# A change to a kernel

A Trainium2 kernel in raw Bass. Each change is traced through the code before it is run; then its result is given, and at the end why.

## The inputs

From the reference program:

~~~python
kernel_name = 'mk_gnn_resnorm_d2_gnn_r32_d7b6f4'
~~~

The reference program's inputs, by name, type and shape:

~~~text
x: float32 [3125, 64]
src: int32 [100000]
dst: int32 [100000]
edge_attr_16: float32 [100000, 16]
L0_gnn_W_att: float32 [64, 16]
L0_gnn_W_i: float32 [64, 64]
L0_gnn_b_i: float32 [64]
L0_gnn_W_j: float32 [64, 64]
L0_gnn_b_j: float32 [64]
L0_gnn_W_v: float32 [64, 64]
L0_gnn_b_v: float32 [64]
L0_gnn_res_dense_W: float32 [3, 64, 64]
L0_gnn_res_dense_b: float32 [3, 64]
L0_gnn_res_res_W: float32 [3, 64, 64]
L0_gnn_res_res_b: float32 [3, 64]
L0_gnn_gate: float32 [64]
L1_gnn_l1_wq: float32 [64, 128]
L1_gnn_l1_bq: float32 [128]
L1_gnn_l1_wk: float32 [64, 128]
L1_gnn_l1_bk: float32 [128]
L1_gnn_l1_wv: float32 [64, 128]
L1_gnn_l1_bv: float32 [128]
L1_gnn_l1_ws: float32 [64, 64]
L1_gnn_l1_bs: float32 [64]
L1_gnn_l2_wq: float32 [64, 128]
L1_gnn_l2_bq: float32 [128]
L1_gnn_l2_wk: float32 [64, 128]
L1_gnn_l2_bk: float32 [128]
L1_gnn_l2_wv: float32 [64, 128]
L1_gnn_l2_bv: float32 [128]
L1_gnn_l2_ws: float32 [64, 64]
L1_gnn_l2_bs: float32 [64]
~~~

## The kernel

This version passes the check below. Parts that the changes do not touch are left out, as marked.

~~~python
from contextlib import ExitStack
import concourse.bass as bass
from concourse import mybir
N = 3125
E = 100000
F = 64
R = 16
P = 125
NT = N // P
G = 8
EP = 128
EJ = -(-E // (EP * 2 * G)) * 2 * G
NG = EJ // G
SHORT = E // EP
LONGS = E - EP * SHORT
TAILG = SHORT // G
assert SHORT + 1 <= EJ and TAILG == NG - 1 and LONGS % 16 == 0
HALF = (NT + 1) // 2
HC = HALF * P
LC = HC // 5
CH = 7
LOADS = 2 * 7 + 2
BLK = 4
MW = 112
D = BLK * MW
ND = CH * D
ON = ND // MW
QN = 5
QUINTS = NT // QN
SLOTS = 28
CBUFS = 3
LEAD = 3
BANKS = 6
EMPTY = 2.0 ** -60
GAP_SCALE = 4.09
GAP_BIAS = -97.2
assert SLOTS == NT + LEAD
assert ND >= N and D <= 512 and MW <= P
FILLS = 50
EARLY_FILLS = 8
FILL = -(-(N * ND + 2 * EP) // (128 * FILLS))
HI = 5
LO = N // HI
LOW = LO + 7
PIECES = 3
BEHIND = 4
KC = N // 2
KEY0 = KC * (ND + 1)
EARLIER = 4 * EP
SPLIT = P // 16 * 16
BIG = 1e30
FLOOR = -1e20
HEADS = 2
EXP_LN_SET = 6
ATT = CH * NT
def build(nc, x, src, dst, edge_attr, W_att, W_i, b_i, W_j, b_j, W_v, b_v, rd_W, rd_b, rr_W, rr_b, gate,
# ... lines 57 to 61 left out
    ALU = mybir.AluOpType
    ACT = mybir.ActivationFunctionType
    AX = mybir.AxisListType.X
    layers = [(wq1, bq1, wk1, bk1, wv1, bv1, ws1, bs1), (wq2, bq2, wk2, bk2, wv2, bv2, ws2, bs2)]
    xj_dram = nc.dram_tensor("xj_rows", [N, F], f32, kind="Internal").ap()
    cnt_dram = nc.dram_tensor("edge_counts", [128 * FILLS * FILL, 1], f32, kind="Internal").ap()
# ... lines 68 to 70 left out
    with ctx:
        ctx.enter_context(nc.allow_non_contiguous_dma(reason="short bias columns"))
        def sb(name, cols, dt=f32):
            return ctx.enter_context(nc.sbuf_tensor(name, [128, cols], dt))
        sems = {}
        def sem(name):
            if name not in sems:
                sems[name] = ctx.enter_context(nc.semaphore(name))
            return sems[name]
        T = sb("scores", SLOTS * HEADS * D)
        XH = sb("nodes_and_gaps", QN * D + ON * F)
# ... lines 82 to 89 left out
        CL = sb("counts_and_logs", CBUFS * QN * D)
        WL = sb("layer_weights", 128 + 128 + 128 + 64)
        BR = sb("bias_rows", 2 * 128 + 64)
        BC = sb("bias_columns", 19)
# ... lines 94 to 99 left out
        PS = ctx.enter_context(nc.psum_tensor("PS", [128, 8, 512], f32))
        def grid(t, a, off=0, b=None, parts=128):
            return t[0:parts, off:off + a * b].rearrange("p (a b) -> p a b", b=b)
        X = CL[0:P, 2000:2000 + (NT + 1) * F].rearrange("p (j h f) -> p j h f", h=2, f=F)
        X1 = X1t[0:P, 0:NT * F].rearrange("p (t f) -> p t f", f=F)
        H = Ht[0:P, 0:NT * F].rearrange("p (t f) -> p t f", f=F)
        BD = grid(SKt, 9, 0, 128)
        BDraw = grid(T, 9, 0, 128)
        xT2 = CL[:, 4600:4600 + HC]
        M = kTt[:, 0:HC]
        Z = qTt[:, 0:HC]
        LG = Vt[:, 0:HC]
        XA = hTt[:, 0:HC]
        XJ = T[:, 1200:1200 + HC]
# ... lines 114 to 116 left out
        def take(n):
            at[0] += n
            return at[0] - n
        def taken(n):
            o = take(n)
            return T[:, o:o + n]
        def taken16(n, dt):
            return taken((n + 1) // 2).bitcast(dt)
# ... lines 125 to 152 left out
        def col(n):
            sc[0] += n
            assert sc[0] <= 192
            return small[:, sc[0] - n:sc[0]]
# ... lines 157 to 166 left out
        AGG = X
        Ts = T[0:P, :].rearrange("p (s h d) -> p s h d", s=SLOTS, h=HEADS)
        RM, MB = (t[0:P, :].rearrange("p (h d) -> p h d", h=HEADS) for t in (Rt, MBt))
        RP = PS[0:P, 6:8, 0:D]
        C5 = [CL[0:P, r * QN * D:(r + 1) * QN * D].rearrange("p (t d) -> p t d", t=QN) for r in range(CBUFS)]
        qT, kT = qTt[:, :], kTt[:, :]
        V = Vt[0:P, :].rearrange("p (t h c) -> p t h c", t=NT, h=HEADS)
        mrow = small[0:MW, 192:192 + BLK * HEADS]
        G5 = [XH[0:P, r * QN * D // 2:(r + 1) * QN * D // 2].bitcast(bf16).rearrange("p (t d) -> p t d", t=QN) for r in range(2)]
        DN, AOn = SKt[:, 0:D], SKt[:, D:2 * D]
        rec = DN
        minus = identk
        o = 2 * D
        head_of = SKt[:, o:o + 128]
        halves = SKt[:, o + 128:o + 192]
        ones = SKt[0:P, o + 192:o + 224]
        O = Ht[0:MW, :].rearrange("p (t f) -> p t f", t=ON)
# ... lines 184 to 187 left out
        def rows_of(l):
            return slice(F * l, F * l + F)
        def wq_(l):
            return WL[rows_of(l), 0:128]
        def wk_(l):
            return WL[rows_of(l), 128:256]
        def wv_(l):
            return WL[rows_of(l), 256:384]
        def ws_(l):
            return WL[rows_of(l), 384:448]
        skip_and_ws = WL[:, 384:448]
        def h_(l, a, n):
            return hTt[rows_of(l), a:a + n]
        def by_vector(c, i):
            return c == CH - 1 and i % QN in (1, 3, 4)
# ... lines 203 to 212 left out
        block_at = [PS[:, j // 4, (j % 4) * P:(j % 4 + 1) * P] for j in range(HALF)]
        node_at = [PS[0:P, j // 4, (j % 4) * 128:(j % 4 + 1) * 128] for j in range(HALF)]
        score_slot = [PS[0:P, 2 * r:2 * r + 2, 0:D] for r in range(2)]
        AO, DEN = PS[:, 4, 0:D], PS[:, 5, 0:D]
        lin5 = PS[:, 0:5, 0:LC]
        def qk_bank(n):
            return PS[:, n % BANKS, 0:D]
        def product(stage, a):
            return PS[:, (5 * stage + a) % 8, 0:LC]
        def cols(v, a):
            return v[:, a * LC:(a + 1) * LC]
        def five(v):
            return v.rearrange("p (a b) -> p a b", a=5)
        def edge_parts(a):
            cut = LONGS * (SHORT + 1)
            return [(slice(0, LONGS), SHORT + 1, a[0:cut]), (slice(LONGS, EP), SHORT, a[cut:E])]
        def load_features(eng, g, u):
            for q, width, rows in edge_parts(edge_attr):
                v = rows.rearrange("(p j) r -> p (j r)", p=q.stop - q.start)
                n = G * R
                if isinstance(g, int) and g == TAILG:
                    n = (width - g * G) * R
                eng.dma_start(f8[u][q, 0:n], v[:, bass.ds(g * (G * R), n)]).then_inc(sem(f"f_loaded{u}"), 16)
        def load_weights(eng, h):
            eng.wait_ge(sem("bd_zeroed"), 1)
            q = slice(64 * h, 64 * h + 64)
            for i, w in enumerate((W_i, W_j, W_v)):
                eng.dma_start(BDraw[q, i, q], w).then_inc(sem("weights_loaded"), 16)
            for i, w in ((3, rd_W), (6, rr_W)):
                eng.dma_start(BDraw[q, i:i + 3, q], w.rearrange("k g f -> g k f")).then_inc(sem("weights_loaded"), 16)
            for i, b in enumerate((b_i, b_j, b_v, gate)):
                eng.dma_start(BC[q, i:i + 1], b.rearrange("(f o) -> f o", o=1)).then_inc(sem("weights_loaded"), 16)
            for i, b in ((4, rd_b), (7, rr_b)):
                eng.dma_start(BC[q, i:i + 3], b.rearrange("k f -> f k")).then_inc(sem("weights_loaded"), 16)
        block = ctx.enter_context(nc.Block())
        @block.sync
        def _(sp):
            xv = x.rearrange("(t p) f -> p t f", p=P)
            for q in (slice(0, SPLIT), slice(SPLIT, P)):
                sp.dma_start(X[q, :, 0, :], xv[q, 0:HALF, :]).then_inc(sem("x_loaded"), 16)
                sp.dma_start(X[q, 0:NT - HALF, 1, :], xv[q, HALF:NT, :]).then_inc(sem("x_loaded"), 16)
            load_weights(sp, 0)
            sp.wait_ge(sem("edges_padded"), 2)
            for a, dest in ((src, src_i), (dst, dst_i)):
                for q, width, keys in edge_parts(a):
                    sp.dma_start(dest[q, 0:width], keys.rearrange("(p j) -> p j", p=q.stop - q.start)
                                 ).then_inc(sem("edges_loaded"), 16)
            sp.dma_start(Watt, W_att).then_inc(sem("watt_loaded"), 16)
            for u in range(2):
                load_features(sp, u, u)
            sp.wait_ge(sem("fills_set"), 1)
            for a in range(FILLS):
                if a == EARLY_FILLS:
                    sp.wait_ge(sem("xj_stored"), 32)
                sp.dma_start(cnt_fills[:, a, :], cfill).then_inc(sem("counts_cleared"), 16)
            for l, (wq, bq, wk, bk, wv, bv, ws, bs) in enumerate(layers):
                for w, dest in ((wq, wq_(l)), (wk, wk_(l)), (wv, wv_(l)), (ws, ws_(l))):
                    sp.dma_start(dest, w).then_inc(sem("layer_weights"), 16)
                for b, i in ((bq, 12 + l), (bk, 14 + l)):
                    sp.dma_start(BC[:, i:i + 1], b.rearrange("(f o) -> f o", o=1)).then_inc(sem("layer_weights"), 16)
                sp.dma_start(BR[:, 128 * l:128 * l + 128], bv.rearrange("(o f) -> o f", o=1).to_broadcast([128, 128])).then_inc(sem("layer_weights"), 16)
            sp.dma_start(BC[F:128, 16:17], layers[0][7].rearrange("(f o) -> f o", o=1)).then_inc(sem("layer_weights"), 16)
            sp.dma_start(BR[:, 256:320], layers[1][7].rearrange("(o f) -> o f", o=1).to_broadcast([128, F])).then_inc(sem("layer_weights"), 16)
            sp.wait_ge(sem("count_added"), 16 * EJ)
            def load(k):
                c, g = k // QUINTS % CH, k % QUINTS
                if k == CBUFS - 1:
                    sp.wait_ge(sem("y_ready"), 5)
                if k >= CBUFS:
                    sp.wait_ge(sem("scored"), QN * (k - CBUFS + 1))
                for q in (slice(0, SPLIT), slice(SPLIT, P)):
                    sp.dma_start(C5[k % CBUFS][q], cnt_rows[q, g * QN:(g + 1) * QN, c * D:(c + 1) * D]).then_inc(sem(f"count_loaded{k % CBUFS}"), 16)
            sp.wait_ge(sem("sum_blocks"), 1)
            for k in range(2 * CH * QUINTS):
                load(k)
            sp.wait_ge(sem("result_ready"), 1)
            full = N // MW
            sp.dma_start(out[0:full * MW, :].rearrange("(t p) f -> p t f", p=MW), O[:, 0:full, :]).then_inc(sem("stored"), 16)
            sp.dma_start(out[full * MW:N, :], O[0:N - full * MW, full, :]).then_inc(sem("stored"), 16)
            sp.wait_ge(sem("stored"), 32)
        @block.gpsimd
        def _(pool):
            nc.gpsimd.memset(BDraw, 0.0).then_inc(sem("bd_zeroed"), 1)
            nc.gpsimd.iota(src_i[:, SHORT:EJ], pattern=[[0, EJ - SHORT]], base=N, channel_multiplier=0).then_inc(sem("edges_padded"), 1)
            nc.gpsimd.memset(T[:, dst_o + SHORT:dst_o + EJ], 0.0).then_inc(sem("edges_padded"), 1)
            nc.gpsimd.memset(ident[:, :], 0.0).then_inc(sem("ident_zeroed"), 1)
            pool.wait_ge(sem("ident_zeroed"), 1)
            nc.gpsimd.affine_select(out=ident[:, :], in_=ident[:, :], compare_op=ALU.not_equal, fill=1.0, base=0,
                                    pattern=[[-1, 128]], channel_multiplier=1).then_inc(sem("ident_ready"), 1)
            nc.gpsimd.memset(Wblk, 0.0).then_inc(sem("wblk_zeroed"), 1)
            nc.gpsimd.memset(cfill, EMPTY).then_inc(sem("fills_set"), 1)
            nc.gpsimd.iota(iota_i, pattern=[[1, LOW]], base=0, channel_multiplier=0).then_inc(sem("iota_set"), 1)
            nc.gpsimd.memset(low, float(EARLIER)).then_inc(sem("low_set"), 1)
            pool.wait_ge(sem("low_set"), 1)
            nc.gpsimd.affine_select(out=low, in_=low, compare_op=ALU.is_gt, fill=1.0, base=EP,
                                    pattern=[[-1, 3 * EP]], channel_multiplier=1).then_inc(sem("low_ready"), 1)
            nc.gpsimd.iota(trash_i, pattern=[[EP, 2]], base=N * ND, channel_multiplier=1).then_inc(sem("trash_iota"), 1)
            def settled():
                pool.sem_inc(sem("pool_waited"), 1)
            def gather(g, u, s):
                pool.indirect_dma_start(gx[u][:, s * F:(s + 1) * F], None, xj_dram,
                                        bass.IndirectOffsetOnAxis(ap=dcur[u][:, s:s + 1], axis=0)
                                        ).then_inc(sem(f"gathered{u}"), 16)
            def scatter(h, s, index, value):
                if s % 2 == 0:
                    pool.wait_ge(sem("count_added"), 16 * G * h + 16 * s)
                    settled()
                pool.indirect_dma_start(cnt_dram, bass.IndirectOffsetOnAxis(ap=index[:, s:s + 1], axis=0),
                                        value[:, s:s + 1], None, compute_op=ALU.add
                                        ).then_inc(sem("count_added"), 16)
            def group(g, u, scatters):
                pool.wait_ge(sem("targets_staged"), g + 1)
                if scatters:
                    pool.wait_ge(sem("counts_staged"), 2 * (g - BEHIND) + 2)
                settled()
                for s in range(0, G, 2):
                    if scatters:
                        for e in range(2):
                            scatter(g - BEHIND, s + e, cidx[u], cnt[u])
                    for e in range(2):
                        gather(g, u, s + e)
            pool.wait_ge(sem("xj_stored"), 32)
            for g in range(BEHIND):
                group(g, g % 2, False)
            pool.wait_ge(sem("counts_cleared"), 16 * FILLS)
            with pool.Fori(BEHIND // 2, NG // 2) as k:
                for u in range(2):
                    group(2 * k + u, u, True)
            pool.wait_ge(sem("indexed"), 2 * NG)
            for h in range(NG - BEHIND, NG):
                for s in range(G):
                    scatter(h, s, cidx_all[:, h * G:(h + 1) * G], cnt_all[:, h * G:(h + 1) * G])
            for l in range(2):
                for c in range(CH):
                    pool.wait_ge(sem("max_spread"), l * CH + c + 1)
                    for i in range(NT):
                        if not by_vector(c, i):
                            t = Ts[:, (l * ATT + c * NT + i) % SLOTS]
                            nc.gpsimd.tensor_tensor(t, t, MB, ALU.subtract).then_inc(sem("shifted"), 1)
        @block.scalar
        def _(act):
            ssp_n, lin_n = [0], [0]
            def load_exp_ln():
                act.add_instruction(mybir.InstLoadActFuncSet(name=nc.get_next_instruction_name(), engine=mybir.EngineType.Activation, act_func_set_id=EXP_LN_SET, ins=[], outs=[]))
            load_exp_ln()
            load_weights(act, 1)
            def ssp(z):
                k = ssp_n[0]
                ssp_n[0] += 1
                act.wait_ge(sem("ssp_done"), k)
                nc.scalar.activation(LG, z, ACT.Abs).then_inc(sem("ssp_abs"), 1)
                act.wait_ge(sem("ssp_abs"), k + 1)
                nc.scalar.activation(LG, LG, ACT.Exp, scale=-1.0).then_inc(sem("ssp_exp"), 1)
                act.wait_ge(sem("ssp_exp"), k + 1)
                nc.scalar.activation(LG, LG, ACT.Ln, scale=0.5, bias=halfc[:, :]).then_inc(sem("ssp_ln"), 1)
            def lin_bias(b):
                lin_n[0] += 1
                act.wait_ge(sem("lin_done"), lin_n[0])
                act.wait_ge(sem("ssp_done"), ssp_n[0])
                nc.scalar.activation(five(Z), lin5, ACT.Identity, bias=BC[:, b:b + 1]).then_inc(sem("lin_used"), 1)
                act.wait_ge(sem("lin_used"), lin_n[0])
            act.wait_ge(sem("x_blocks"), 1)
            nc.scalar.activation(xT2[:, 0:1500].rearrange("p (a b) -> p a b", a=3), pairs[0], ACT.Copy).then_inc(sem("xT_copied"), 1)
            nc.scalar.activation(xT2[:, 1500:HC].rearrange("p (a b) -> p a b", a=1), pairs[1], ACT.Copy).then_inc(sem("xT_copied"), 1)
            act.wait_ge(sem("xT_copied"), 2)
            act.wait_ge(sem("half_set"), 1)
            ssp(xT2)
            act.wait_ge(sem("bd_in_psum"), 1)
            nc.scalar.activation(BD[:, 0:8, :].rearrange("p (a b) c -> p a (b c)", a=2), PS[:, 4:6, :], ACT.Copy).then_inc(sem("bd_ready"), 1)
            nc.scalar.activation(BD[:, 8, :], PS[:, 6, 0:128], ACT.Copy).then_inc(sem("bd_ready"), 1)
            act.wait_ge(sem("watt_in_psum"), 1)
# ... lines 384 to 401 left out
            def copy_fT(g):
                act.wait_ge(sem("fT_in_psum"), g + 1)
                act.wait_ge(sem("g_in_psum"), g)
                nc.scalar.activation(fT, PS[:, 7, 0:EP], ACT.Copy).then_inc(sem("fT_copied"), 1)
            def edge_group(g, last):
                act.wait_ge(sem("messages"), g + 1)
                nc.scalar.activation(pieces[:, 0, :], msg, ACT.Copy).then_inc(sem("piece1"), 1)
                act.wait_ge(sem("left1"), g + 1)
                nc.scalar.activation(pieces[:, 1, :], left, ACT.Copy).then_inc(sem("piece2"), 1)
                if not last:
                    copy_fT(g + 1)
# ... lines 413 to 425 left out
            for k in range(4):
                for a in range(5):
# ... lines 428 to 436 left out
                    act.wait_ge(sem("block_exp"), n + 1)
                    nc.scalar.activation(cols(LG, a), cols(LG, a), ACT.Ln, scale=0.5, bias=halfc[:, :]).then_inc(sem("block_ln"), 1)
            act.wait_ge(sem("y_in_psum"), 1)
            for h in range(2):
                nc.scalar.activation(H[:, HALF * h:HALF * h + 12, :].rearrange("p (a b) f -> p a b f", a=3),
                                     PS[0:P, 0:3, :].rearrange("p a (b h f) -> p a b h f", h=2, f=F)[:, :, :, h, :],
                                     ACT.Copy).then_inc(sem("y_nodes"), 1)
            nc.scalar.activation(H[:, 12, :], PS[0:P, 3, 0:F], ACT.Copy).then_inc(sem("y_nodes"), 1)
            def ln_act(k, rows, squares, var):
                act.wait_ge(sem("ln_centered"), k + 1)
                nc.scalar.activation(squares, rows, ACT.Square).then_inc(sem("ln_squared"), 1)
                act.wait_ge(sem("ln_var"), k + 1)
                nc.scalar.activation(var, var, ACT.Sqrt).then_inc(sem("ln_std"), 1)
# ... lines 450 to 456 left out
            def logs(k):
                act.wait_ge(sem(f"count_loaded{k % CBUFS}"), 32 * (k // CBUFS + 1))
                nc.scalar.activation(C5[k % CBUFS], C5[k % CBUFS], ACT.Ln, scale=2.0).then_inc(sem("logged"), 1)
                act.wait_ge(sem("logged"), k + 1)
                if k >= 2:
                    act.wait_ge(sem("scores_in_psum"), QN * (k - 1))
                nc.scalar.activation(G5[k % 2], C5[k % CBUFS], ACT.Exp, scale=-GAP_SCALE, bias=BC[0:P, 17:18]).then_inc(sem("gaps_ready"), 1)
            act.wait_ge(sem("gap_bias_set"), 2)
            for l in range(2):
# ... lines 466 to 470 left out
                if l == 0:
                    for k in range(2):
                        logs(k)
                def spread(c):
                    act.wait_ge(sem("max_in_psum"), l * CH + c + 1)
                    nc.scalar.activation(MB, PS[0:P, 6:8, 0:D], ACT.Copy).then_inc(sem("max_spread"), 1)
                def exps(c, i):
                    act.wait_ge(sem("shifted_by_vector" if by_vector(c, i) else "shifted"), shifts[l, c, i])
                    t = Ts[:, (l * ATT + c * NT + i) % SLOTS]
                    nc.scalar.activation(t, t, ACT.Exp).then_inc(sem("weighed"), 1)
                def copy_sums(c):
                    act.wait_ge(sem("weighted_sums"), l * ATT + (c + 1) * NT)
                    nc.scalar.activation(DN, DEN, ACT.Identity, bias=BC[:, 18:19]).then_inc(sem("sums_out"), 1)
                def next_h(c):
                    act.wait_ge(sem("projected"), l * CH + c + 1)
                    nc.scalar.activation(h_(1, c * D, D), PS[F:128, 4, 0:D], ACT.Identity, bias=BC[F:128, 16:17]).then_inc(sem("attended"), 1)
                for c in range(CH + 1):
                    for i in range(NT):
                        if c:
                            exps(c - 1, i)
                        if l == 0 and c >= 2 and i == 0:
                            next_h(c - 2)
                        k = QUINTS * (l * CH + c) + i // QN + 2
                        if c < CH and i % QN == 2 and k < 2 * CH * QUINTS:
                            logs(k)
                    if c:
                        copy_sums(c - 1)
                    if c < CH:
                        spread(c)
                if l == 0:
                    next_h(CH - 1)
            ln_act(1, O, osq, ovar)
        @block.vector
        def _(dve):
            ssp_n, lin_n = [0], [0]
            def ssp(z, dest):
                ssp_n[0] += 1
                dve.wait_ge(sem("ssp_ln"), ssp_n[0])
                nc.vector.scalar_tensor_tensor(dest, z, 0.0, LG, ALU.max, ALU.add).then_inc(sem("ssp_done"), 1)
            chain = [0]
            def link(ins):
                chain[0] += 1
                ins.then_inc(sem("vector_chain"), 1)
                dve.wait_ge(sem("vector_chain"), chain[0])
            nc.vector.memset(BC[:, 17:18], GAP_BIAS).then_inc(sem("gap_bias_set"), 1)
            nc.vector.memset(BC[:, 18:19], 0.5e-16).then_inc(sem("gap_bias_set"), 1)
            nc.vector.memset(halfc[:, :], 0.5).then_inc(sem("half_set"), 1)
            nc.vector.memset(X[:, HALF - 1, 1, :], 0.0).then_inc(sem("pad_zeroed"), 1)
            dve.wait_ge(sem("ident_ready"), 1)
            nc.vector.tensor_copy(identh[:, :], ident[:, :]).then_inc(sem("ident16_ready"), 1)
            nc.vector.tensor_scalar(identk[:, :], ident[:, :], float(ND), None, ALU.mult).then_inc(sem("ident16_ready"), 1)
            for k in range(HI):
                nc.vector.memset(hi_k[:, k, :], float(k)).then_inc(sem("hi_numbers"), 1)
# ... lines 524 to 546 left out
            def stage_targets(g, u):
                nc.vector.tensor_copy(dcur[u], dst_i[:, bass.ds(g * G, G)]).then_inc(sem("targets_staged"), 1)
            def stage_counts(h, u, first):
                if not first:
                    dve.wait_ge(sem("count_added"), 16 * G * (h - 1))
                nc.vector.tensor_copy(cidx[u], cidx_all[:, bass.ds(h * G, G)]).then_inc(sem("counts_staged"), 1)
                nc.vector.tensor_copy(cnt[u], cnt_all[:, bass.ds(h * G, G)]).then_inc(sem("counts_staged"), 1)
            def stage_keys(g):
                dve.wait_ge(sem("keys_in_psum"), 2 * g)
                nc.vector.tensor_copy(srch, srch_all[:, bass.ds(g * G, G)]).then_inc(sem("keys_staged"), 1)
                nc.vector.tensor_copy(dsth, dsth_all[:, bass.ds(g * G, G)]).then_inc(sem("keys_staged"), 1)
                nc.vector.tensor_copy(keyc, key_all[:, bass.ds(g * G, G)]).then_inc(sem("key_columns"), 1)
# ... lines 559 to 573 left out
            def match_low(g, s, first):
                if not first:
                    dve.wait_ge(sem("tile_summed"), G * (g - 1) + s + 1)
                nc.vector.tensor_scalar(onehot[:, s, :], iota_h, los[:, s:s + 1], None, ALU.is_equal).then_inc(sem("low_matched"), 1)
# ... lines 578 to 616 left out
            def edge_group(g, u, k, first=False, counts=None, last=False, end=False):
                if not end:
                    stage_keys(g + 1)
                compute(g, u, k, first, counts, last)
                if not end:
                    dedupe(g + 1)
# ... lines 623 to 641 left out
            dve.sem_inc(sem("sums_ready"), 1)
# ... lines 643 to 671 left out
            def layernorm(k, rows, total, squares, var, dest):
                over = list(rows.shape)
                link(nc.vector.tensor_reduce(total, rows, AX, ALU.add))
                link(nc.vector.tensor_scalar(total, total, 1.0 / F, None, ALU.mult))
                nc.vector.tensor_tensor(rows, rows, total.unsqueeze(2).to_broadcast(over), ALU.subtract).then_inc(sem("ln_centered"), 1)
                dve.wait_ge(sem("ln_squared"), k + 1)
                link(nc.vector.tensor_reduce(var, squares, AX, ALU.add))
                nc.vector.tensor_scalar(var, var, 1.0 / F, 1e-5, ALU.mult, ALU.add).then_inc(sem("ln_var"), 1)
                dve.wait_ge(sem("ln_std"), k + 1)
                link(nc.vector.reciprocal(var, var))
                return nc.vector.tensor_tensor(dest, rows, var.unsqueeze(2).to_broadcast(over), ALU.mult)
# ... lines 683 to 690 left out
            for h in range(HEADS):
                q = slice(F * h, F * h + F)
                nc.vector.tensor_scalar(halves[q, :], ident[q, q], 0.5, None, ALU.mult).then_inc(sem("patterns_set"), 1)
            nc.vector.memset(ones, 1.0).then_inc(sem("patterns_set"), 1)
            nc.vector.tensor_scalar(minus[:, :], ident[:, :], -1.0, None, ALU.mult).then_inc(sem("patterns_set"), 1)
            for l in range(2):
                if l:
                    dve.wait_ge(sem("projected"), CH)
                    nc.vector.tensor_copy(WL[0:F, 384:448], ident[0:F, 0:F]).then_inc(sem("skip_set"), 1)
                for c in range(CH):
                    dve.wait_ge(sem("qk_in_psum"), 2 * (CH * l + c) + 1)
                    nc.vector.tensor_scalar(kT[:, c * D:(c + 1) * D], qk_bank(2 * c), BC[:, 14 + l:15 + l], None, ALU.add).then_inc(sem("k_copied"), 1)
                bv = BR[0:P, 128 * l:128 * l + 128]
                for b in range(7):
# ... lines 705 to 709 left out
                def score(c, i):
                    n = l * ATT + c * NT + i
                    k = n // QN
                    dve.wait_ge(sem("logged"), k + 1)
                    if n >= SLOTS:
                        dve.wait_ge(sem("weighted_sums"), n - SLOTS + 1)
                    dve.wait_ge(sem("scores_in_psum"), n + 1)
                    nc.vector.tensor_tensor(Ts[:, n % SLOTS], score_slot[n % 2],
                                            C5[k % CBUFS][:, i % QN].unsqueeze(1).to_broadcast([P, HEADS, D]), ALU.add).then_inc(sem("scored"), 1)
                def running(c, i):
                    n = l * ATT + c * NT + i
                    done = (l * CH + c) * (NT - 1) + i - 1
                    dve.wait_ge(sem("scored"), n + 1)
                    if i > 1:
                        dve.wait_ge(sem("max_run"), done)
                    if i == 1:
                        dve.wait_ge(sem("max_spread"), l * CH + c)
                    nc.vector.tensor_tensor(RM if i == NT - 1 else RP, RP if i > 1 else Ts[:, (n - 1) % SLOTS], Ts[:, n % SLOTS], ALU.max
                                            ).then_inc(sem("max_run"), 1)
                def column_max(c):
                    dve.wait_ge(sem("max_moved"), l * CH + c + 1)
                    nc.vector.tensor_reduce(mrow.rearrange("p (h b) -> p h b", h=HEADS),
                                            PS[0:MW, 6:8, 0:BLK * P].rearrange("p h (b c) -> p h b c", b=BLK), AX, ALU.max
                                            ).then_inc(sem("max_reduced"), 1)
                    dve.wait_ge(sem("max_reduced"), l * CH + c + 1)
                    nc.vector.tensor_scalar(mrow, mrow, FLOOR, None, ALU.max).then_inc(sem("max_ready"), 1)
                def shift(c, i):
                    dve.wait_ge(sem("max_spread"), l * CH + c + 1)
                    t = Ts[:, (l * ATT + c * NT + i) % SLOTS]
                    nc.vector.tensor_tensor(t, t, MB, ALU.subtract).then_inc(sem("shifted_by_vector"), 1)
                def normalize(c):
                    dve.wait_ge(sem("sums_spread"), l * CH + c + 1)
                    link(nc.vector.reciprocal(rec, DEN))
                    nc.vector.tensor_tensor(AOn, AO, rec, ALU.mult).then_inc(sem("normalized"), 1)
                def outputs(c):
                    dve.wait_ge(sem("projected"), l * CH + c + 1)
                    nc.vector.tensor_tensor(O[:, BLK * c:BLK * c + BLK, :], PS[0:MW, 4, 0:BLK * F].rearrange("p (t f) -> p t f", t=BLK),
                                            BR[0:MW, 256:320].unsqueeze(1).to_broadcast([MW, BLK, F]), ALU.add).then_inc(sem("attended"), 1)
                for c in range(CH + 1):
                    if c >= 2:
                        normalize(c - 2)
                    for i in range(NT):
                        if c >= 2 and i == LEAD and l:
                            outputs(c - 2)
                        if c < CH:
                            score(c, i)
# ... lines 756 to 759 left out
                            column_max(c)
                        if c and by_vector(c - 1, i):
                            shift(c - 1, i)
                normalize(CH - 1)
                if l:
                    outputs(CH - 1)
            dve.wait_ge(sem("attended"), 2 * CH)
            layernorm(1, O, osum, osq, ovar, O).then_inc(sem("result_ready"), 1)
        @block.tensor
        def _(pe):
            lin_n = [0]
            def lin(w, v):
                pe.wait_ge(sem("lin_used"), lin_n[0])
                lin_n[0] += 1
                for a in range(5):
                    ins = nc.tensor.matmul(PS[:, a, 0:LC], BD[:, w, :], v[:, a * LC:(a + 1) * LC], start=True, stop=True)
                ins.then_inc(sem("lin_done"), 1)
            pe.wait_ge(sem("ident_ready"), 1)
            pe.wait_ge(sem("x_loaded"), 64)
            pe.wait_ge(sem("pad_zeroed"), 1)
            def to_features(a, name):
                for j in range(HALF):
                    ins = nc.tensor.transpose(block_at[j], a[:, j, :, :].rearrange("p h f -> p (h f)"), ident[0:P, 0:P])
                ins.then_inc(sem(name), 1)
            def to_nodes(a, name):
                for j in range(HALF):
                    ins = nc.tensor.transpose(node_at[j], a[:, j * P:(j + 1) * P], ident[:, :])
                ins.then_inc(sem(name), 1)
            to_features(X, "x_blocks")
            pe.wait_ge(sem("weights_loaded"), 16 * 22)
            for i in range(9):
                ins = nc.tensor.transpose(PS[:, 4 + i // 4, (i % 4) * 128:(i % 4 + 1) * 128], BDraw[:, i, :], ident[:, :])
            ins.then_inc(sem("bd_in_psum"), 1)
            pe.wait_ge(sem("watt_loaded"), 16)
            nc.tensor.transpose(PS[0:R, 7, 0:F], Watt, ident[0:F, 0:F]).then_inc(sem("watt_in_psum"), 1)
# ... lines 795 to 804 left out
            def match_keys(g, b):
                pe.wait_ge(sem("keys_staged"), 2 * g + 2)
                pe.wait_ge(sem("matched"), G * g + 4 * b)
                for s in range(4 * b, 4 * b + 4):
                    o = (s - 4 * b) * EP
                    nc.tensor.matmul(PS[:, 5, o:o + EP], srch[:, s:s + 1].to_broadcast([EP, EP]), identk[:, :], start=True, stop=False)
                    ins = nc.tensor.matmul(PS[:, 5, o:o + EP], dsth[:, s:s + 1].to_broadcast([EP, EP]), identh[:, :], start=False, stop=True)
                ins.then_inc(sem("keys_in_psum"), 1)
            def turn_features(g, u, k):
                pe.wait_ge(sem(f"f_loaded{u}"), 32 * (k + 1))
                pe.wait_ge(sem("fT_copied"), g)
                nc.tensor.transpose(PS[:, 7, 0:EP], f8[u], ident[:, :]).then_inc(sem("fT_in_psum"), 1)
            def filters(g):
                pe.wait_ge(sem("fT_copied"), g + 1)
                pe.wait_ge(sem("messages"), g)
                nc.tensor.matmul(PS[:, 6, :], fT, Wblk, start=True, stop=True).then_inc(sem("g_in_psum"), 1)
            def sum_tile(g, s, first):
                pe.wait_ge(sem("low_matched"), G * g + s + 1)
                pe.wait_ge(sem("tile_spread"), HI * (G * g + s + 1))
                for b in range(HI):
                    for i in range(PIECES):
                        ins = nc.tensor.matmul(PS[:, b, 0:HI * F], onehot[:, s, b * P:b * P + 128], spread[:, s, i].rearrange("p h f -> p (h f)"),
                                               start=first and s == 0 and i == 0, stop=False, skip_group_check=True)
                ins.then_inc(sem("tile_summed"), 1)
            def edge_group(g, u, k, first, last):
                for s in range(G):
                    sum_tile(g, s, first)
                    if last:
                        continue
                    if s == 2:
                        match_keys(g + 1, 0)
                        turn_features(g + 1, 1 - u, k + u)
                    if s == 5:
                        match_keys(g + 1, 1)
                        filters(g + 1)
# ... lines 840 to 851 left out
            pe.wait_ge(sem("sums_ready"), 1)
# ... lines 853 to 869 left out
            for b in range(7):
                n = min(4, NT - 4 * b)
                for t in range(n):
                    ins = nc.tensor.transpose(PS[0:F, b, t * P:(t + 1) * P], X1[:, 4 * b + t, :], ident[0:P, 0:P])
                ins.then_inc(sem("h_block"), 1)
            pe.wait_ge(sem("hT_copied"), 7)
            pe.wait_ge(sem("hT_cleared"), 1)
            for l in range(2):
                if l:
                    pe.wait_ge(sem("attended"), CH)
                for c in range(CH):
                    for j, (w, copied) in enumerate(((wk_(l), "k_copied"), (wq_(l), "q_copied"))):
                        if c >= BANKS // 2:
                            pe.wait_ge(sem(copied), CH * l + c - BANKS // 2 + 1)
                        nc.tensor.matmul(qk_bank(2 * c + j), w, h_(l, c * D, D), start=True, stop=True).then_inc(sem("qk_in_psum"), 1)
                for b in range(7):
                    if b >= 2:
                        pe.wait_ge(sem("v_copied"), 7 * l + b - 1)
                    for t in range(4 * b, min(4 * b + 4, NT)):
                        ins = nc.tensor.matmul(PS[0:P, 6 + b % 2, t % 4 * 128:(t % 4 + 1) * 128], h_(l, t * P, P), wv_(l), start=True, stop=True)
                    ins.then_inc(sem("v_in_psum"), 1)
                pe.wait_ge(sem("q_copied"), CH * (l + 1))
                pe.wait_ge(sem("k_copied"), CH * (l + 1))
                pe.wait_ge(sem("v_copied"), 7 * (l + 1))
                pe.wait_ge(sem("patterns_set"), 8)
                def scores(c, i):
                    n = l * ATT + c * NT + i
                    if n >= 2:
                        pe.wait_ge(sem("scored"), n - 1)
                    if i % QN == 0:
                        pe.wait_ge(sem("gaps_ready"), n // QN + 1)
                    for h in range(HEADS):
                        nc.tensor.matmul(score_slot[n % 2][:, h, :], minus[0:P, 0:P], G5[n // QN % 2][:, i % QN, :], start=True, stop=False)
                    for h in range(HEADS):
                        q = slice(F * h, F * h + F)
                        ins = nc.tensor.matmul(score_slot[n % 2][:, h, :], kT[q, i * P:(i + 1) * P], qT[q, c * D:(c + 1) * D], start=False, stop=True)
                    ins.then_inc(sem("scores_in_psum"), 1)
                def move_max(c):
                    pe.wait_ge(sem("max_run"), (l * CH + c + 1) * (NT - 1))
                    for q in range(BLK * HEADS):
                        ins = nc.tensor.transpose(PS[0:MW, 6 + q // BLK, q % BLK * P:(q % BLK + 1) * P], Rt[0:P, q * MW:(q + 1) * MW], ident[0:P, 0:P])
                    ins.then_inc(sem("max_moved"), 1)
                def spread_max(c):
                    pe.wait_ge(sem("max_ready"), l * CH + c + 1)
                    for q in range(BLK * HEADS):
                        ins = nc.tensor.matmul(PS[0:P, 6 + q // BLK, q % BLK * MW:(q % BLK + 1) * MW], mrow[:, q:q + 1].to_broadcast([MW, P]),
                                               ident[0:MW, 0:MW], start=True, stop=True)
                    ins.then_inc(sem("max_in_psum"), 1)
                def weighted(c, i):
                    n = l * ATT + c * NT + i
                    pe.wait_ge(sem("weighed"), n + 1)
                    if i == 0 and c:
                        pe.wait_ge(sem("attended"), l * CH + c)
                    for h in range(HEADS):
                        nc.tensor.matmul(AO[F * h:F * h + F, :], V[:, i, h, :], Ts[:, n % SLOTS, h, :],
                                         start=i == 0, stop=i == NT - 1, skip_group_check=True)
                    if i % 2 == 0 and i < NT - 1:
                        return
                    for e in range(i - i % 2, i + 1):
                        for h in range(HEADS):
                            g = 2 * (e % 2) + h
                            ins = nc.tensor.matmul(DEN[32 * g:32 * g + 32, :], ones, Ts[:, (n - i + e) % SLOTS, h, :],
                                                   start=e < 2, stop=e >= NT - 2, skip_group_check=True)
                    ins.then_inc(sem("weighted_sums"), 1 + i % 2)
                def spread_sums(c):
                    pe.wait_ge(sem("sums_out"), l * CH + c + 1)
                    nc.tensor.matmul(DEN, head_of, DN, start=True, stop=True).then_inc(sem("sums_spread"), 1)
                def project(c):
                    pe.wait_ge(sem("normalized"), l * CH + c + 1)
                    if l == 1:
                        pe.wait_ge(sem("skip_set"), 1)
                    if l == 0:
                        nc.tensor.matmul(PS[F:128, 4, 0:D], halves, AOn, start=True, stop=False)
                        nc.tensor.matmul(PS[F:128, 4, 0:D], ws_(0), h_(0, c * D, D), start=False, stop=True).then_inc(sem("projected"), 1)
                        return
                    for q in range(BLK):
                        to, a = PS[0:MW, 4, q * F:(q + 1) * F], c * D + q * MW
                        nc.tensor.matmul(to, AOn[:, q * MW:(q + 1) * MW], halves, start=True, stop=False)
                        ins = nc.tensor.matmul(to, hTt[:, a:a + MW], skip_and_ws, start=False, stop=True)
                    ins.then_inc(sem("projected"), 1)
                for c in range(CH + 1):
                    for i in range(LEAD):
                        if c < CH:
                            scores(c, i)
                    if c >= 2:
                        project(c - 2)
                    for i in range(NT):
                        if c:
                            weighted(c - 1, i)
                        if c < CH and i + LEAD < NT:
                            scores(c, i + LEAD)
                        if c < CH and i == NT - 2:
                            move_max(c)
# ... lines 963 to 967 left out
_INS = ['x', 'src', 'dst', 'edge_attr_16', 'L0_gnn_W_att', 'L0_gnn_W_i', 'L0_gnn_b_i', 'L0_gnn_W_j', 'L0_gnn_b_j', 'L0_gnn_W_v', 'L0_gnn_b_v', 'L0_gnn_res_dense_W', 'L0_gnn_res_dense_b', 'L0_gnn_res_res_W', 'L0_gnn_res_res_b', 'L0_gnn_gate', 'L1_gnn_l1_wq', 'L1_gnn_l1_bq', 'L1_gnn_l1_wk', 'L1_gnn_l1_bk', 'L1_gnn_l1_wv', 'L1_gnn_l1_bv', 'L1_gnn_l1_ws', 'L1_gnn_l1_bs', 'L1_gnn_l2_wq', 'L1_gnn_l2_bq', 'L1_gnn_l2_wk', 'L1_gnn_l2_bk', 'L1_gnn_l2_wv', 'L1_gnn_l2_bv', 'L1_gnn_l2_ws', 'L1_gnn_l2_bs']
_OUTS = [((3125, 64), 'float32')]
def kernel(**inputs):
# ... lines 971 to 976 left out
    for name in _INS:
        a = _np.ascontiguousarray(inputs[name])
        arrays[f"in_{name}_dram"] = a
        args.append(nc.dram_tensor(f"in_{name}_dram", a.shape, _mybir.dt.from_np(a.dtype), kind="ExternalInput").ap())
    for i, (shape, dtype) in enumerate(_OUTS):
        dt = _mybir.dt.from_np(_np.dtype(dtype))
        args.append(nc.dram_tensor(f"out_{i}_dram", shape, dt, kind="ExternalOutput").ap())
# ... lines 984 to 987 left out
~~~

## The check

Each version is built for the chip and then run in the instruction-level simulator with its race detector on. The run must end, and the outputs must be finite and agree with the reference within bounds. A version can fail by a data race, a semaphore race, a deadlock, NaN or inf, wrong values, a read of memory that it has not written, or a refusal by the build. The simulator fills memory that was never written with NaN and refuses most reads of bytes that still belong to an earlier tile.

## Change 1, to the kernel above

~~~diff
--- before.py
+++ after.py
@@ -30,6 +30,9 @@
 SLOTS = 28
 CBUFS = 3
 LEAD = 3
+PART = 16
+PP = PART + LEAD
+INVERT = 11
 BANKS = 6
 EMPTY = 2.0 ** -60
 GAP_SCALE = 4.09
@@ -174,7 +177,6 @@
         mrow = small[0:MW, 192:192 + BLK * HEADS]
         G5 = [XH[0:P, r * QN * D // 2:(r + 1) * QN * D // 2].bitcast(bf16).rearrange("p (t d) -> p t d", t=QN) for r in range(2)]
         DN, AOn = SKt[:, 0:D], SKt[:, D:2 * D]
-        rec = DN
         minus = identk
         o = 2 * D
         head_of = SKt[:, o:o + 128]
@@ -213,6 +215,9 @@
         block_at = [PS[:, j // 4, (j % 4) * P:(j % 4 + 1) * P] for j in range(HALF)]
         node_at = [PS[0:P, j // 4, (j % 4) * 128:(j % 4 + 1) * 128] for j in range(HALF)]
         score_slot = [PS[0:P, 2 * r:2 * r + 2, 0:D] for r in range(2)]
+        part_bank = 2 * (PP % 2)
+        def slot_of(i):
+            return (i + (i >= PP)) % 2
         AO, DEN = PS[:, 4, 0:D], PS[:, 5, 0:D]
         lin5 = PS[:, 0:5, 0:LC]
         def qk_bank(n):
@@ -343,12 +348,19 @@
                 for s in range(G):
                     scatter(h, s, cidx_all[:, h * G:(h + 1) * G], cnt_all[:, h * G:(h + 1) * G])
             for l in range(2):
+                def normalize(c):
+                    pool.wait_ge(sem("sums_out"), 2 * (l * CH + c + 1))
+                    pool.wait_ge(sem("sums_inverted"), 2 * (l * CH + c + 1))
+                    nc.gpsimd.tensor_tensor(AOn, AOn, DN, ALU.mult).then_inc(sem("normalized"), 1)
                 for c in range(CH):
                     pool.wait_ge(sem("max_spread"), l * CH + c + 1)
                     for i in range(NT):
                         if not by_vector(c, i):
                             t = Ts[:, (l * ATT + c * NT + i) % SLOTS]
                             nc.gpsimd.tensor_tensor(t, t, MB, ALU.subtract).then_inc(sem("shifted"), 1)
+                        if c and i == INVERT + 3:
+                            normalize(c - 1)
+                normalize(CH - 1)
         @block.scalar
         def _(act):
             ssp_n, lin_n = [0], [0]
@@ -457,6 +469,7 @@
             def logs(k):
                 act.wait_ge(sem(f"count_loaded{k % CBUFS}"), 32 * (k // CBUFS + 1))
                 nc.scalar.activation(C5[k % CBUFS], C5[k % CBUFS], ACT.Ln, scale=2.0).then_inc(sem("logged"), 1)
+            def gaps(k):
                 act.wait_ge(sem("logged"), k + 1)
                 if k >= 2:
                     act.wait_ge(sem("scores_in_psum"), QN * (k - 1))
@@ -471,6 +484,7 @@
                 if l == 0:
                     for k in range(2):
                         logs(k)
+                        gaps(k)
                 def spread(c):
                     act.wait_ge(sem("max_in_psum"), l * CH + c + 1)
                     nc.scalar.activation(MB, PS[0:P, 6:8, 0:D], ACT.Copy).then_inc(sem("max_spread"), 1)
@@ -480,23 +494,37 @@
                     nc.scalar.activation(t, t, ACT.Exp).then_inc(sem("weighed"), 1)
                 def copy_sums(c):
                     act.wait_ge(sem("weighted_sums"), l * ATT + (c + 1) * NT)
+                    act.wait_ge(sem("projected"), l * CH + c)
                     nc.scalar.activation(DN, DEN, ACT.Identity, bias=BC[:, 18:19]).then_inc(sem("sums_out"), 1)
+                    nc.scalar.activation(AOn, AO, ACT.Copy).then_inc(sem("sums_out"), 1)
+                def copy_spread(c):
+                    act.wait_ge(sem("sums_spread"), l * CH + c + 1)
+                    nc.scalar.activation(DN, DEN, ACT.Copy).then_inc(sem("sums_ready"), 1)
                 def next_h(c):
                     act.wait_ge(sem("projected"), l * CH + c + 1)
-                    nc.scalar.activation(h_(1, c * D, D), PS[F:128, 4, 0:D], ACT.Identity, bias=BC[F:128, 16:17]).then_inc(sem("attended"), 1)
+                    nc.scalar.activation(h_(1, c * D, D), PS[F:128, part_bank, 0:D], ACT.Identity, bias=BC[F:128, 16:17]).then_inc(sem("attended"), 1)
                 for c in range(CH + 1):
                     for i in range(NT):
                         if c:
                             exps(c - 1, i)
-                        if l == 0 and c >= 2 and i == 0:
+                        if l == 0 and c >= 2 and i == PART + 2:
                             next_h(c - 2)
                         k = QUINTS * (l * CH + c) + i // QN + 2
-                        if c < CH and i % QN == 2 and k < 2 * CH * QUINTS:
+                        if c < CH and i % QN == 2 and i < NT - QN and k < 2 * CH * QUINTS:
                             logs(k)
+                            gaps(k)
+                        k = QUINTS * (l * CH + c) + 1
+                        if c and i == 1 and k < 2 * CH * QUINTS:
+                            gaps(k)
                     if c:
                         copy_sums(c - 1)
                     if c < CH:
                         spread(c)
+                    if c:
+                        copy_spread(c - 1)
+                    k = QUINTS * (l * CH + c) + QUINTS + 1
+                    if c < CH and k < 2 * CH * QUINTS:
+                        logs(k)
                 if l == 0:
                     next_h(CH - 1)
             ln_act(1, O, osq, ovar)
@@ -714,7 +742,7 @@
                     if n >= SLOTS:
                         dve.wait_ge(sem("weighted_sums"), n - SLOTS + 1)
                     dve.wait_ge(sem("scores_in_psum"), n + 1)
-                    nc.vector.tensor_tensor(Ts[:, n % SLOTS], score_slot[n % 2],
+                    nc.vector.tensor_tensor(Ts[:, n % SLOTS], score_slot[slot_of(i)],
                                             C5[k % CBUFS][:, i % QN].unsqueeze(1).to_broadcast([P, HEADS, D]), ALU.add).then_inc(sem("scored"), 1)
                 def running(c, i):
                     n = l * ATT + c * NT + i
@@ -737,19 +765,19 @@
                     dve.wait_ge(sem("max_spread"), l * CH + c + 1)
                     t = Ts[:, (l * ATT + c * NT + i) % SLOTS]
                     nc.vector.tensor_tensor(t, t, MB, ALU.subtract).then_inc(sem("shifted_by_vector"), 1)
-                def normalize(c):
-                    dve.wait_ge(sem("sums_spread"), l * CH + c + 1)
-                    link(nc.vector.reciprocal(rec, DEN))
-                    nc.vector.tensor_tensor(AOn, AO, rec, ALU.mult).then_inc(sem("normalized"), 1)
+                def invert(c, part):
+                    dve.wait_ge(sem("sums_ready"), l * CH + c + 1)
+                    q = DN[:, part * D // 2:(part + 1) * D // 2]
+                    nc.vector.reciprocal(q, q).then_inc(sem("sums_inverted"), 1)
                 def outputs(c):
                     dve.wait_ge(sem("projected"), l * CH + c + 1)
-                    nc.vector.tensor_tensor(O[:, BLK * c:BLK * c + BLK, :], PS[0:MW, 4, 0:BLK * F].rearrange("p (t f) -> p t f", t=BLK),
+                    nc.vector.tensor_tensor(O[:, BLK * c:BLK * c + BLK, :], PS[0:MW, part_bank, 0:BLK * F].rearrange("p (t f) -> p t f", t=BLK),
                                             BR[0:MW, 256:320].unsqueeze(1).to_broadcast([MW, BLK, F]), ALU.add).then_inc(sem("attended"), 1)
                 for c in range(CH + 1):
-                    if c >= 2:
-                        normalize(c - 2)
                     for i in range(NT):
-                        if c >= 2 and i == LEAD and l:
+                        if c >= 2 and i in (INVERT, INVERT + 2):
+                            invert(c - 2, (i - INVERT) // 2)
+                        if c >= 2 and i == PP and l:
                             outputs(c - 2)
                         if c < CH:
                             score(c, i)
@@ -760,7 +788,8 @@
                             column_max(c)
                         if c and by_vector(c - 1, i):
                             shift(c - 1, i)
-                normalize(CH - 1)
+                for part in range(2):
+                    invert(CH - 1, part)
                 if l:
                     outputs(CH - 1)
             dve.wait_ge(sem("attended"), 2 * CH)
@@ -895,14 +924,16 @@
                 def scores(c, i):
                     n = l * ATT + c * NT + i
                     if n >= 2:
-                        pe.wait_ge(sem("scored"), n - 1)
+                        pe.wait_ge(sem("scored"), n if i == PP else n - 2 if i == PP + 1 else n - 1)
+                    if c >= 2 and i == PP + 1:
+                        pe.wait_ge(sem("attended"), l * CH + c - 1)
                     if i % QN == 0:
                         pe.wait_ge(sem("gaps_ready"), n // QN + 1)
                     for h in range(HEADS):
-                        nc.tensor.matmul(score_slot[n % 2][:, h, :], minus[0:P, 0:P], G5[n // QN % 2][:, i % QN, :], start=True, stop=False)
+                        nc.tensor.matmul(score_slot[slot_of(i)][:, h, :], minus[0:P, 0:P], G5[n // QN % 2][:, i % QN, :], start=True, stop=False)
                     for h in range(HEADS):
                         q = slice(F * h, F * h + F)
-                        ins = nc.tensor.matmul(score_slot[n % 2][:, h, :], kT[q, i * P:(i + 1) * P], qT[q, c * D:(c + 1) * D], start=False, stop=True)
+                        ins = nc.tensor.matmul(score_slot[slot_of(i)][:, h, :], kT[q, i * P:(i + 1) * P], qT[q, c * D:(c + 1) * D], start=False, stop=True)
                     ins.then_inc(sem("scores_in_psum"), 1)
                 def move_max(c):
                     pe.wait_ge(sem("max_run"), (l * CH + c + 1) * (NT - 1))
@@ -918,13 +949,15 @@
                 def weighted(c, i):
                     n = l * ATT + c * NT + i
                     pe.wait_ge(sem("weighed"), n + 1)
-                    if i == 0 and c:
-                        pe.wait_ge(sem("attended"), l * CH + c)
+                    if i == 0 and l * CH + c:
+                        pe.wait_ge(sem("sums_out"), 2 * (l * CH + c))
                     for h in range(HEADS):
                         nc.tensor.matmul(AO[F * h:F * h + F, :], V[:, i, h, :], Ts[:, n % SLOTS, h, :],
                                          start=i == 0, stop=i == NT - 1, skip_group_check=True)
                     if i % 2 == 0 and i < NT - 1:
                         return
+                    if i == 1 and l * CH + c:
+                        pe.wait_ge(sem("sums_ready"), l * CH + c)
                     for e in range(i - i % 2, i + 1):
                         for h in range(HEADS):
                             g = 2 * (e % 2) + h
@@ -936,14 +969,15 @@
                     nc.tensor.matmul(DEN, head_of, DN, start=True, stop=True).then_inc(sem("sums_spread"), 1)
                 def project(c):
                     pe.wait_ge(sem("normalized"), l * CH + c + 1)
+                    pe.wait_ge(sem("scored"), l * ATT + min(ATT, (c + 2) * NT + PP - 1))
                     if l == 1:
                         pe.wait_ge(sem("skip_set"), 1)
                     if l == 0:
-                        nc.tensor.matmul(PS[F:128, 4, 0:D], halves, AOn, start=True, stop=False)
-                        nc.tensor.matmul(PS[F:128, 4, 0:D], ws_(0), h_(0, c * D, D), start=False, stop=True).then_inc(sem("projected"), 1)
+                        nc.tensor.matmul(PS[F:128, part_bank, 0:D], halves, AOn, start=True, stop=False)
+                        nc.tensor.matmul(PS[F:128, part_bank, 0:D], ws_(0), h_(0, c * D, D), start=False, stop=True).then_inc(sem("projected"), 1)
                         return
                     for q in range(BLK):
-                        to, a = PS[0:MW, 4, q * F:(q + 1) * F], c * D + q * MW
+                        to, a = PS[0:MW, part_bank, q * F:(q + 1) * F], c * D + q * MW
                         nc.tensor.matmul(to, AOn[:, q * MW:(q + 1) * MW], halves, start=True, stop=False)
                         ins = nc.tensor.matmul(to, hTt[:, a:a + MW], skip_and_ws, start=False, stop=True)
                     ins.then_inc(sem("projected"), 1)
@@ -951,11 +985,11 @@
                     for i in range(LEAD):
                         if c < CH:
                             scores(c, i)
-                    if c >= 2:
-                        project(c - 2)
                     for i in range(NT):
                         if c:
                             weighted(c - 1, i)
+                        if c >= 2 and i == PART:
+                            project(c - 2)
                         if c < CH and i + LEAD < NT:
                             scores(c, i + LEAD)
                         if c < CH and i == NT - 2:
~~~

### Trace

1. Hunks in order.
 - Constants: `PART = 16`, `PP = 19`, `INVERT = 11`.
 - `rec` is removed. `part_bank = 2 * (19 % 2) = 2`, and `slot_of(i)` replaces `n % 2`.
 - Pool: new `normalize`, AOn times DN (SBUF), waiting on `sums_out` and `sums_inverted`.
 - ACT: `logs` is split into `logs` and `gaps`. `copy_sums` now increments `sums_out` twice (DN from bank 5, AOn from bank 4). New `copy_spread` writes DN from DEN and increments `sums_ready`. `next_h` reads bank 2. Call places move.
 - DVE: `invert` takes the reciprocal of half of DN at a time. `outputs` reads bank 2 at i = 19.
 - PE: score waits change. `weighted` waits on `sums_out` and `sums_ready`. `project` writes bank 2 at i = 16.

2. Score slots. `slot_of(17)` = 1, `slot_of(18)` = 0, `slot_of(19)` = 20 % 2 = 0, `slot_of(20)` = 1, `slot_of(24)` = 1, and the next chunk's tile 0 takes slot 0. Does tile 19 overwrite tile 18 before it is read? Its wait is `scored >= n`, which covers tile 18. Tile 20 reuses slot 1 (banks 2, 3), last used by tile 17. Its wait `n - 2` covers tile 17. Tile 21 takes slot 0 with `n - 1`, which covers tile 19. For tile 0, n = 25 waits for 24, which covers tile 23 in slot 0. These closed.

3. Bank 2 for projections. `project(c - 2)` runs at PE i = 16, after tiles 0..18 of chunk c were issued. Its wait is `scored >= (c + 2) * NT + 18` counted from its own argument, meaning chunk c with tiles up to 17 at least, so slot 1 has been read. Tile 20 then waits `attended >= l * CH + c - 1`, the count after chunk c - 2 is attended. DVE runs `outputs(c - 2)` at i = 19 before `score(c, 19)`, and ACT runs `next_h` at i = 18. Neither needs tile 20, so no cycle shows here.

4. Score and gap tables. `gaps(k)` still waits `logged >= k + 1` and, for k >= 2, `scores_in_psum >= QN * (k - 1)`. For chunk 0, `logs` for k = 2, 3, 4, 5 are at i = 2, 7, 12, 17 with their gaps. k = 6 gets `logs` at the chunk's end (5 * 0 + 5 + 1) and `gaps` at chunk 1, i = 1 (5 * 1 + 1). Each k appears once. At l = 1, k = 36 is logged at the end of l = 0, c = 6, and `gaps(36)` comes at c = 7, i = 1 of l = 0 (5 * 7 + 1 = 36). Counts agree.

5. Operands of the moved work. Pool's `normalize` touches only SKt columns in SBUF, so the ban on GpSimd in PSUM is kept. `DN[:, 0:224]` and `DN[:, 224:448]` cover D = 448. ACT reads AO and DEN from PSUM, which is allowed. AOn is written by ACT before Pool reads it, with `sums_out >= 2 * (l * CH + c + 1)`. No new allocation is made.

6. `sums_out` is now incremented twice per chunk: 2 after chunk 0, 4 after chunk 1. Which waits use it? Pool uses `2 * (...)`, and `weighted` uses `2 * (l * CH + c)`. The third is `spread_sums`, whose first line lies between two hunks and is unchanged: `pe.wait_ge(sem("sums_out"), l * CH + c + 1)`. For l = 0, c = 0 it waits for 1, which the DN copy of chunk 0 gives. For c = 1 it waits for 2, which `copy_sums(0)` already gave. For c = 6 it waits for 7, while `copy_sums(5)` left 12. At l = 1, c = 0 it waits for 8, with 14 already there.

7. Does anything else hold `spread_sums(1)` behind `copy_sums(1)`? Its call is among the left-out lines after the PE loop over i; only its own body is printed. PE's other waits by then include `weighed` and `sums_out >= 2` at `weighted(1, 0)`, `sums_ready >= 1`, and possibly `max_ready` of `spread_max`. None comes from `copy_sums(1)`, and none can: `copy_sums(1)` itself waits `weighted_sums >= 50`, the increment of PE's last `weighted(1, 24)`. So `nc.tensor.matmul(DEN, head_of, DN, ...)` for chunk 1 is free to start while ACT runs `activation(DN, DEN, ...)`. PE reads DN while ACT writes it, and PE writes bank 5 while ACT reads it. The Trainium skill's PSUM page says a TensorE write against a ScalarE read in one bank and quadrant raises a collision rather than stalling. Reading the old DN would also give wrong sums.

8. Is the hand-over in `sums_ready` sound? The same name is already used: `dve.sem_inc(sem("sums_ready"), 1)` before, and `pe.wait_ge(sem("sums_ready"), 1)`. So it stands at 1 before any `copy_spread`. `invert(0)` waits for 1 and is met at once; `weighted(1, 1)` waits for 1 and is met too. Chunk 0 has indirect cover: `weighed` for chunk 1 comes from ACT instructions queued after `copy_spread(0)`, and `logged >= 13` before DVE's i = 11 of chunk 2 comes later on ACT as well.

9. The last chunk of a layer has no such cover. After the loop DVE runs `invert(6, part)` waiting for `sums_ready >= 7`, reached by 1 + copies 0..5. In the c = 7 trip DVE has no `score`, and its shifts need `max_spread >= 7`. ACT's `copy_sums(6)` waits for `weighted_sums` 175 and `projected` 6. Neither orders it against `invert(6)`. Pool's `normalize(5)` reading DN is not ordered with it either. DVE can invert DN while Pool reads it or before ACT writes it. This is a second, later data race.

10. Could one of these be a hang first? Every faulty wait asks for too little, and the extra increments only raise values, so these waits are released too early and block nothing. Nor does an early `sums_inverted` block Pool. Is the two-engine use of `sums_ready` a semaphore race first? DVE's single increment precedes the attention phase, and PE's early wait for 1 precedes all of ACT's increments, so it is ordered. That closes it.

11. Weighing. The unchanged `l * CH + c + 1` in `spread_sums` fails from chunk 1 of the first layer: PE's matmul on DN and DEN is unordered with ACT's copy, on every schedule. It comes well before the end-of-layer race of step 9. Wrong sums would follow, but the race is met first. The forecast is a data race on DN and PSUM bank 5.

Verdict before the run: it fails with a data race (chance of passing: 3 in 100).

### Result

The version failed with a data race.

~~~text
PsumBankConflict: PSUM bank conflict (core 0): Activation READ(PS) and the earlier PE WRITE(PS) both use PSUM bank 5, partitions 0-31, and nothing orders them: the earlier instruction is PE instruction #14247 and engine Activation is only synchronized with PE instructions through #14238.
Prior Instruction I-8493 :  PE Matmult wait:S[sums_out]>=2 out=[dt.float32@PS_set+2560:[[4096, 128], [1, 448]]] in=[dt.float32@dense_weights_set:[[1152, 128], [1, 448]], dt.float32@dense_weights_set+896:[[1152, 128], [1, 128]]] start_tensor_calc=True stop_tensor_calc=True tile_size=(128, 128) tile_position=(0, 0)  update:S[sums_spread]++1
Current Instruction I-1670 : ACT Activation wait:S[projected]>=1 out=[dt.float32@dense_weights_set:[[1152, 128], [1, 448]]] in=[dt.float32@PS_set+2560:[[4096, 128], [1, 448]], dt.float32@bias_columns_set+18:[[19, 128], [1, 1]], 1, 0] func=ActivationFunctionType.Identity  update:S[sums_out]++1
~~~

## Why change 1 failed

Another version passed the same check. Against the failing version:

~~~diff
--- before.py
+++ after.py
@@ -499,7 +499,7 @@
                     nc.scalar.activation(AOn, AO, ACT.Copy).then_inc(sem("sums_out"), 1)
                 def copy_spread(c):
                     act.wait_ge(sem("sums_spread"), l * CH + c + 1)
-                    nc.scalar.activation(DN, DEN, ACT.Copy).then_inc(sem("sums_ready"), 1)
+                    nc.scalar.activation(DN, DEN, ACT.Copy).then_inc(sem("spread_copied"), 1)
                 def next_h(c):
                     act.wait_ge(sem("projected"), l * CH + c + 1)
                     nc.scalar.activation(h_(1, c * D, D), PS[F:128, part_bank, 0:D], ACT.Identity, bias=BC[F:128, 16:17]).then_inc(sem("attended"), 1)
@@ -766,7 +766,7 @@
                     t = Ts[:, (l * ATT + c * NT + i) % SLOTS]
                     nc.vector.tensor_tensor(t, t, MB, ALU.subtract).then_inc(sem("shifted_by_vector"), 1)
                 def invert(c, part):
-                    dve.wait_ge(sem("sums_ready"), l * CH + c + 1)
+                    dve.wait_ge(sem("spread_copied"), l * CH + c + 1)
                     q = DN[:, part * D // 2:(part + 1) * D // 2]
                     nc.vector.reciprocal(q, q).then_inc(sem("sums_inverted"), 1)
                 def outputs(c):
@@ -957,7 +957,7 @@
                     if i % 2 == 0 and i < NT - 1:
                         return
                     if i == 1 and l * CH + c:
-                        pe.wait_ge(sem("sums_ready"), l * CH + c)
+                        pe.wait_ge(sem("spread_copied"), l * CH + c)
                     for e in range(i - i % 2, i + 1):
                         for h in range(HEADS):
                             g = 2 * (e % 2) + h
@@ -965,7 +965,7 @@
                                                    start=e < 2, stop=e >= NT - 2, skip_group_check=True)
                     ins.then_inc(sem("weighted_sums"), 1 + i % 2)
                 def spread_sums(c):
-                    pe.wait_ge(sem("sums_out"), l * CH + c + 1)
+                    pe.wait_ge(sem("sums_out"), 2 * (l * CH + c) + 1)
                     nc.tensor.matmul(DEN, head_of, DN, start=True, stop=True).then_inc(sem("sums_spread"), 1)
                 def project(c):
                     pe.wait_ge(sem("normalized"), l * CH + c + 1)
~~~

The change makes `copy_sums` increment `sums_out` twice per chunk, for the DN copy and the AOn copy, but `spread_sums` still waits `pe.wait_ge(sem("sums_out"), l * CH + c + 1)`. For l = 0, c = 1 that is 2, a value `copy_sums(0)` already reached. The PE matmul `nc.tensor.matmul(DEN, head_of, DN, ...)` of chunk 1 therefore need not wait for `copy_sums(1)`. The message names this pair: I-8493, `wait:S[sums_out]>=2`, writes bank 5, and I-1670, with `wait:S[projected]>=1`, reads bank 5 into DN; ACT is synchronized with PE only through #14238, the matmul being #14247. In the kernel before the change one increment per chunk matched that wait.

The repair's line `2 * (l * CH + c) + 1` demands the DN copy of the same chunk, 3 for chunk 1, so the read of DEN and the write of DN are finished. That is a cure. The rename to `spread_copied` does not touch this pair; it removes the extra count that DVE's `dve.sem_inc(sem("sums_ready"), 1)` gave.

The deciding rule is in the message: a TensorE write and a ScalarE read in one PSUM bank and quadrant with nothing ordering them are reported; by the Trainium skill's PSUM page the two at once raise a collision, and the colliding read mostly returns wrong data. The result on a chip could be wrong too, with stale DN as a further risk (not run).

The trace in hindsight. Steps 6 and 7 decided it, and the message confirms the wait of 2, bank 5 and the PE/ACT pair. Step 3 holds: `(c + 2) * NT + PP - 1` is 50 + 18 = 68 for c = 0, which covers chunk 2's tiles 0 to 17, and "Tile 20 then waits `attended >= l * CH + c - 1`, the count after chunk c - 2 is attended" is right too. Step 7 rested on the left-out call of `spread_sums`. The second fault, steps 8 and 9, is absent from the passing version, which counts `spread_copied` from zero; no message shows it.

To carry over. When an instruction is added that increments an existing semaphore, recompute every wait on that name, including those in functions the diff leaves alone, and check that a reused name does not already carry a count.
